# Layer-0 edge pass: building the equal-target matrix on ScalarE instead of VectorE, with a deeper ring and retuned pipeline leads

A Trainium2 kernel in raw Bass, reviewed for correctness before it was run.

## The reference

~~~python
import numpy as np
import jax
import jax.numpy as jnp
def _softmax(x, axis=-1):
    return jax.nn.softmax(x, axis=axis)
def _gelu(x):
    return jax.nn.gelu(x, approximate=True)
def _silu(x):
    return jax.nn.silu(x)
def _sigmoid(x):
    return jax.nn.sigmoid(x)
def _layernorm(x, axis=-1, eps=1e-05):
    m = jnp.mean(x, axis=axis, keepdims=True)
    v = jnp.var(x, axis=axis, keepdims=True)
    return (x - m) / jnp.sqrt(v + eps)
def _scatter_add(tgt, idx, src, axis=0):
    return tgt.at[idx].add(src)
def _segment_sum(src, seg, n):
    return jax.ops.segment_sum(src, seg, n)
kernel_name = 'mk_gnn_resnorm_d2_gnn_r8_f4b518'
def setup_inputs(seed: int=0):
    np.random.seed(seed)
    _w = jnp.asarray
    def _rec_inputs():
        import jax
        import jax.numpy as jnp
        _gk = jax.random.key(seed)
        x = -1.686e-05 + 1 * jax.random.normal(jax.random.fold_in(_gk, 1), (6250, 160), jnp.float32)
        src = jax.random.randint(jax.random.fold_in(_gk, 2), (100000,), 0, 6250, jnp.int32)
        dst = jax.random.randint(jax.random.fold_in(_gk, 3), (100000,), 0, 6250, jnp.int32)
        _o = jnp.argsort(dst, stable=True)
        src = src[_o]
        dst = dst[_o]
        edge_attr_10 = jax.random.uniform(jax.random.fold_in(_gk, 12), (100000, 10), jnp.float32, 0.0, 1)
        edge_attr_32 = 0.000196303 + 1.00016 * jax.random.normal(jax.random.fold_in(_gk, 13), (100000, 32), jnp.float32)
        edge_attr_4 = -0.000107899 + 1.00008 * jax.random.normal(jax.random.fold_in(_gk, 14), (100000, 4), jnp.float32)
        node_vec1 = -0.00915711 + 0.999674 * jax.random.normal(jax.random.fold_in(_gk, 16), (6250, 1), jnp.float32)
        return (x, src, dst, edge_attr_10, edge_attr_32, edge_attr_4, node_vec1)
    x, src, dst, edge_attr_10, edge_attr_32, edge_attr_4, node_vec1 = _rec_inputs()
    def _L0_gnn_setup():
        import jax, jax.numpy as jnp
        import numpy as np
        MUL0_N, MUL1_N = (64, 32)
        MUL0_E, MUL1_E = (8, 8)
        MUL0_H, MUL1_H = (64, 32)
        N_NODES, N_EDGES = (6250, 100000)
        D_NODE = MUL0_N + 3 * MUL1_N
        D_EDGE = MUL0_E + 3 * MUL1_E
        D_HID = MUL0_H + 3 * MUL1_H
        def _split(x, mul0, mul1):
            s = x[..., :mul0]
            v = x[..., mul0:].reshape(x.shape[0], mul1, 3)
            return (s, v)
        def fctp_messages(x, e, W1, W2, W3, W4):
            xs, xv = _split(x, MUL0_N, MUL1_N)
            es, ev = _split(e, MUL0_E, MUL1_E)
            inv_sqrt2 = 1.0 / np.sqrt(2.0)
            s1 = jnp.einsum('ea,eb,abc->ec', xs, es, W1) * (1.0 / np.sqrt(MUL0_N * MUL0_E))
            s2 = jnp.einsum('eai,ebi,abc->ec', xv, ev, W2) * (1.0 / (np.sqrt(3.0) * np.sqrt(MUL1_N * MUL1_E)))
            out_s = (s1 + s2) * inv_sqrt2
            v1 = jnp.einsum('ea,ebi,abc->eci', xs, ev, W3) * (1.0 / np.sqrt(MUL0_N * MUL1_E))
            v2 = jnp.einsum('eai,eb,abc->eci', xv, es, W4) * (1.0 / np.sqrt(MUL1_N * MUL0_E))
            out_v = (v1 + v2) * inv_sqrt2
            return jnp.concatenate([out_s, out_v.reshape(out_v.shape[0], -1)], axis=-1)
        key = jax.random.key(seed)
        ks = jax.random.split(key, 12)
        node_features = jax.random.normal(ks[0], (N_NODES, D_NODE), dtype=jnp.float32)
        edge_index = jax.random.randint(ks[1], (2, N_EDGES), 0, N_NODES, dtype=jnp.int64)
        edge_attr_tensor = jax.random.normal(ks[2], (N_EDGES, D_EDGE), dtype=jnp.float32)
        node_attr_scalar_raw = jax.random.normal(ks[3], (N_NODES, 1), dtype=jnp.float32)
        W1 = jax.random.normal(ks[4], (MUL0_N, MUL0_E, MUL0_H), dtype=jnp.float32)
        W2 = jax.random.normal(ks[5], (MUL1_N, MUL1_E, MUL0_H), dtype=jnp.float32)
        W3 = jax.random.normal(ks[6], (MUL0_N, MUL1_E, MUL1_H), dtype=jnp.float32)
        W4 = jax.random.normal(ks[7], (MUL1_N, MUL0_E, MUL1_H), dtype=jnp.float32)
        Wm = jax.random.normal(ks[8], (D_HID, D_HID), dtype=jnp.float32) / np.sqrt(D_HID)
        bm = jnp.zeros((D_HID,), dtype=jnp.float32)
        Wu = jax.random.normal(ks[9], (D_NODE + D_HID, D_NODE), dtype=jnp.float32) / np.sqrt(D_NODE + D_HID)
        bu = jnp.zeros((D_NODE,), dtype=jnp.float32)
        return {'node_features': node_features, 'edge_index': edge_index, 'edge_attr_tensor': edge_attr_tensor, 'node_attr_scalar_raw': node_attr_scalar_raw, 'W1': W1, 'W2': W2, 'W3': W3, 'W4': W4, 'Wm': Wm, 'bm': bm, 'Wu': Wu, 'bu': bu}
    _L0_gnn_all = _L0_gnn_setup()
    _L0_gnn_in = {k: v for k, v in _L0_gnn_all.items() if k in ('W1', 'W2', 'W3', 'W4', 'Wm', 'bm', 'Wu', 'bu')}
    del _L0_gnn_all
    def _L1_gnn_setup():
        import jax, jax.numpy as jnp
        import numpy as np
        N_NODES = 6250
        N_EDGES = 100000
        MUL0, MUL1 = (64, 32)
        N_BASIS, N_RADIAL = (10, 100)
        W_NUMEL = 192
        NUM_NEIGHBORS = 16.0
        INV_SQRT3 = np.float32(1.0 / np.sqrt(3.0))
        RELU_GAIN = np.float32(np.sqrt(2.0))
        FAN_L2 = np.float32(np.sqrt(MUL0 + MUL1))
        def _fctp_scalar_attr(x0, x1, a, W0, W1):
            o0 = x0 @ W0 * a * (1.0 / np.sqrt(W0.shape[0]))
            o1 = jnp.einsum('nud,uw->nwd', x1, W1) * a[..., None] * (1.0 / np.sqrt(W1.shape[0]))
            return (o0, o1)
        key = jax.random.key(seed)
        ks = jax.random.split(key, 16)
        return {'node_input': jax.random.normal(ks[0], (N_NODES, MUL0 + 3 * MUL1), jnp.float32), 'node_attr': jnp.ones((N_NODES, 1), jnp.float32), 'edge_attr': jax.random.normal(ks[1], (N_EDGES, 4), jnp.float32), 'edge_length_embedded': jax.random.uniform(ks[2], (N_EDGES, N_BASIS), dtype=jnp.float32), 'W_si0': jax.random.normal(ks[3], (MUL0, MUL0), jnp.float32), 'W_si1': jax.random.normal(ks[4], (MUL1, MUL1), jnp.float32), 'W_l1_0': jax.random.normal(ks[5], (MUL0, MUL0), jnp.float32), 'W_l1_1': jax.random.normal(ks[6], (MUL1, MUL1), jnp.float32), 'W_l2_00': jax.random.normal(ks[7], (MUL0, MUL0), jnp.float32), 'W_l2_10': jax.random.normal(ks[8], (MUL1, MUL0), jnp.float32), 'W_l2_01': jax.random.normal(ks[9], (MUL0, MUL1), jnp.float32), 'W_l2_11': jax.random.normal(ks[10], (MUL1, MUL1), jnp.float32), 'W_fc1': jax.random.normal(ks[11], (N_BASIS, N_RADIAL), jnp.float32), 'W_fc2': jax.random.normal(ks[12], (N_RADIAL, W_NUMEL), jnp.float32), 'edge_src': jax.random.randint(ks[13], (N_EDGES,), 0, N_NODES), 'edge_dst': jax.random.randint(ks[14], (N_EDGES,), 0, N_NODES)}
    _L1_gnn_all = _L1_gnn_setup()
    _L1_gnn_in = {k: v for k, v in _L1_gnn_all.items() if k in ('W_si0', 'W_si1', 'W_l1_0', 'W_l1_1', 'W_l2_00', 'W_l2_10', 'W_l2_01', 'W_l2_11', 'W_fc1', 'W_fc2')}
    del _L1_gnn_all
    return {'x': x, 'src': src, 'dst': dst, 'edge_attr_10': edge_attr_10, 'edge_attr_32': edge_attr_32, 'edge_attr_4': edge_attr_4, 'node_vec1': node_vec1, 'L0_gnn_W1': _L0_gnn_in['W1'], 'L0_gnn_W2': _L0_gnn_in['W2'], 'L0_gnn_W3': _L0_gnn_in['W3'], 'L0_gnn_W4': _L0_gnn_in['W4'], 'L0_gnn_Wm': _L0_gnn_in['Wm'], 'L0_gnn_bm': _L0_gnn_in['bm'], 'L0_gnn_Wu': _L0_gnn_in['Wu'], 'L0_gnn_bu': _L0_gnn_in['bu'], 'L1_gnn_W_si0': _L1_gnn_in['W_si0'], 'L1_gnn_W_si1': _L1_gnn_in['W_si1'], 'L1_gnn_W_l1_0': _L1_gnn_in['W_l1_0'], 'L1_gnn_W_l1_1': _L1_gnn_in['W_l1_1'], 'L1_gnn_W_l2_00': _L1_gnn_in['W_l2_00'], 'L1_gnn_W_l2_10': _L1_gnn_in['W_l2_10'], 'L1_gnn_W_l2_01': _L1_gnn_in['W_l2_01'], 'L1_gnn_W_l2_11': _L1_gnn_in['W_l2_11'], 'L1_gnn_W_fc1': _L1_gnn_in['W_fc1'], 'L1_gnn_W_fc2': _L1_gnn_in['W_fc2']}
def reference(x, src, dst, edge_attr_10, edge_attr_32, edge_attr_4, node_vec1, L0_gnn_W1, L0_gnn_W2, L0_gnn_W3, L0_gnn_W4, L0_gnn_Wm, L0_gnn_bm, L0_gnn_Wu, L0_gnn_bu, L1_gnn_W_si0, L1_gnn_W_si1, L1_gnn_W_l1_0, L1_gnn_W_l1_1, L1_gnn_W_l2_00, L1_gnn_W_l2_10, L1_gnn_W_l2_01, L1_gnn_W_l2_11, L1_gnn_W_fc1, L1_gnn_W_fc2):
    import jax
    import jax.numpy as jnp
    def _L0_gnn_ref(node_features, edge_index, edge_attr_tensor, node_attr_scalar_raw, W1, W2, W3, W4, Wm, bm, Wu, bu):
        import jax, jax.numpy as jnp
        import numpy as np
        MUL0_N, MUL1_N = (64, 32)
        MUL0_E, MUL1_E = (8, 8)
        MUL0_H, MUL1_H = (64, 32)
        N_NODES, N_EDGES = (6250, 100000)
        D_NODE = MUL0_N + 3 * MUL1_N
        D_EDGE = MUL0_E + 3 * MUL1_E
        D_HID = MUL0_H + 3 * MUL1_H
        def _split(x, mul0, mul1):
            s = x[..., :mul0]
            v = x[..., mul0:].reshape(x.shape[0], mul1, 3)
            return (s, v)
        def fctp_messages(x, e, W1, W2, W3, W4):
            xs, xv = _split(x, MUL0_N, MUL1_N)
            es, ev = _split(e, MUL0_E, MUL1_E)
            inv_sqrt2 = 1.0 / np.sqrt(2.0)
            s1 = jnp.einsum('ea,eb,abc->ec', xs, es, W1) * (1.0 / np.sqrt(MUL0_N * MUL0_E))
            s2 = jnp.einsum('eai,ebi,abc->ec', xv, ev, W2) * (1.0 / (np.sqrt(3.0) * np.sqrt(MUL1_N * MUL1_E)))
            out_s = (s1 + s2) * inv_sqrt2
            v1 = jnp.einsum('ea,ebi,abc->eci', xs, ev, W3) * (1.0 / np.sqrt(MUL0_N * MUL1_E))
            v2 = jnp.einsum('eai,eb,abc->eci', xv, es, W4) * (1.0 / np.sqrt(MUL1_N * MUL0_E))
            out_v = (v1 + v2) * inv_sqrt2
            return jnp.concatenate([out_s, out_v.reshape(out_v.shape[0], -1)], axis=-1)
        row, col = (edge_index[0], edge_index[1])
        tp = fctp_messages(node_features[col], edge_attr_tensor, W1, W2, W3, W4)
        messages = tp @ Wm + bm
        agg = jax.ops.segment_sum(messages, row, num_segments=N_NODES)
        upd = jnp.concatenate([node_features, agg], axis=-1) @ Wu + bu
        return node_features + upd
    def _L1_gnn_ref(node_input, node_attr, edge_src, edge_dst, edge_attr, edge_length_embedded, W_si0, W_si1, W_l1_0, W_l1_1, W_l2_00, W_l2_10, W_l2_01, W_l2_11, W_fc1, W_fc2):
        import jax, jax.numpy as jnp
        import numpy as np
        N_NODES = 6250
        N_EDGES = 100000
        MUL0, MUL1 = (64, 32)
        N_BASIS, N_RADIAL = (10, 100)
        W_NUMEL = 192
        NUM_NEIGHBORS = 16.0
        INV_SQRT3 = np.float32(1.0 / np.sqrt(3.0))
        RELU_GAIN = np.float32(np.sqrt(2.0))
        FAN_L2 = np.float32(np.sqrt(MUL0 + MUL1))
        def _fctp_scalar_attr(x0, x1, a, W0, W1):
            o0 = x0 @ W0 * a * (1.0 / np.sqrt(W0.shape[0]))
            o1 = jnp.einsum('nud,uw->nwd', x1, W1) * a[..., None] * (1.0 / np.sqrt(W1.shape[0]))
            return (o0, o1)
        N = node_input.shape[0]
        x0 = node_input[:, :MUL0]
        x1 = node_input[:, MUL0:].reshape(N, MUL1, 3)
        a = node_attr
        h = jax.nn.relu(edge_length_embedded @ W_fc1 * (1.0 / np.sqrt(N_BASIS))) * RELU_GAIN
        w = h @ W_fc2 * (1.0 / np.sqrt(N_RADIAL))
        w0, w1, w2, w3 = (w[:, :64], w[:, 64:128], w[:, 128:160], w[:, 160:192])
        si0, si1 = _fctp_scalar_attr(x0, x1, a, W_si0, W_si1)
        l0, l1 = _fctp_scalar_attr(x0, x1, a, W_l1_0, W_l1_1)
        y0 = l0[edge_src]
        y1 = l1[edge_src]
        e0 = edge_attr[:, :1]
        e1 = edge_attr[:, 1:4]
        m0 = w0 * y0 * e0
        m1 = (w1 * y0)[:, :, None] * e1[:, None, :]
        m2 = (w2 * e0)[:, :, None] * y1
        m3 = w3 * jnp.einsum('eud,ed->eu', y1, e1) * INV_SQRT3
        inv = np.float32(1.0 / np.sqrt(NUM_NEIGHBORS))
        s0 = jax.ops.segment_sum(m0, edge_dst, num_segments=N) * inv
        s1 = jax.ops.segment_sum(m1, edge_dst, num_segments=N) * inv
        s2 = jax.ops.segment_sum(m2, edge_dst, num_segments=N) * inv
        s3 = jax.ops.segment_sum(m3, edge_dst, num_segments=N) * inv
        o0 = (s0 @ W_l2_00 + s3 @ W_l2_10) * a / FAN_L2
        o1 = (jnp.einsum('nud,uw->nwd', s1, W_l2_01) + jnp.einsum('nud,uw->nwd', s2, W_l2_11)) * a[..., None] / FAN_L2
        out0 = si0 + 0.5 * o0
        out1 = si1 + 0.5 * o1
        return jnp.concatenate([out0, out1.reshape(N, 3 * MUL1)], axis=1)
    edge_index = jnp.stack([src, dst])
    x = _layernorm(x + _L0_gnn_ref(x, edge_index, edge_attr_32, node_vec1, L0_gnn_W1, L0_gnn_W2, L0_gnn_W3, L0_gnn_W4, L0_gnn_Wm, L0_gnn_bm, L0_gnn_Wu, L0_gnn_bu), axis=-1)
    x = _layernorm(x + _L1_gnn_ref(x, node_vec1, src, dst, edge_attr_4, edge_attr_10, L1_gnn_W_si0, L1_gnn_W_si1, L1_gnn_W_l1_0, L1_gnn_W_l1_1, L1_gnn_W_l2_00, L1_gnn_W_l2_10, L1_gnn_W_l2_01, L1_gnn_W_l2_11, L1_gnn_W_fc1, L1_gnn_W_fc2), axis=-1)
    return x
_drawn_inputs = setup_inputs
def setup_inputs(seed=0):
    import zlib
    import numpy as np
    out = dict(_drawn_inputs(seed))
    spreads = {'L0_gnn_bm': (0.0, 0.1), 'L0_gnn_bu': (0.0, 0.28)}
    factors = {}
    for name, (base, spread) in spreads.items():
        noise = np.random.default_rng([zlib.crc32(name.encode()), seed]).standard_normal(out[name].shape)
        drawn = base * np.exp(spread * noise) if base else spread * noise
        out[name] = jnp.asarray(drawn.astype(out[name].dtype))
    for name, factor in factors.items():
        out[name] = (out[name] * factor).astype(out[name].dtype)
    return out
~~~

## The kernel before

This version passed the check below.

Parts that the change does not touch are left out, as marked.

~~~python
import math
from contextlib import ExitStack
import concourse.bass as bass
from concourse import mybir
F32 = mybir.dt.float32
I32 = mybir.dt.int32
BF16 = mybir.dt.bfloat16
ALU = mybir.AluOpType
ACT = mybir.ActivationFunctionType
AX = mybir.AxisListType
P = 128
NODES, EDGES = 6250, 100000
BLOCKS = 50
NODE_ROWS = BLOCKS * P
TILES = 784
PAD_NODE = NODES
CHUNK = 16
CHUNKS = TILES // CHUNK
WINDOW = 4
SPAN = 40
FAST_BLOCKS = -(-NODES // P)
TPB = 18
BLOCK_EDGES = TPB * P
TABLE_ROWS = NODE_ROWS + P
DUMP = NODE_ROWS
S, V, D = 64, 32, 160
NB = 32
GW = NB * D
MW = D + 1
UW = 384
COPIES = 4
EPS = 1e-5
# ... lines 33 to 36 left out
class Chain:
    def __init__(self, eng, sem, base=0):
        self.eng, self.sem, self.base, self.n = eng, sem, base, 0
    def step(self, ins):
        self.n += 1
        return ins.then_inc(self.sem, 1)
    def settle(self):
        self.eng.wait_ge(self.sem, self.base + self.n)
    def link(self, ins):
        self.step(ins)
        self.settle()
def skewed(eng, tiles, unroll, *stages, at_body=None):
    most = max(lead for lead, _ in stages)
    loops = (tiles - max(most, 1)) // unroll
# ... lines 51 to 54 left out
    with eng.Fori(0, loops) as i:
        if at_body:
            at_body(i)
        for k in range(unroll):
            for lead, fn in stages:
                fn(i + (k + lead) // unroll, (k + lead) % unroll)
    for step in range(loops * unroll, tiles):
        if at_body and step % unroll == 0:
            at_body(step // unroll)
        for lead, fn in stages:
            if step + lead < tiles:
# ... lines 66 to 74 left out
def build_program(nc, t, out):
    ctx = ExitStack()
    with ctx:
        def sb(name, shape, dt=F32, where=ctx):
            return where.enter_context(nc.sbuf_tensor(name, shape, dt))
        def ps(name, shape, where=ctx):
            return where.enter_context(nc.psum_tensor(name, shape, F32))
        def sem(name, where=ctx):
            return where.enter_context(nc.semaphore(name))
        def dram(name, shape):
            return nc.dram_tensor(name, shape, F32).ap()
        v = Shared()
        v.sb, v.ps, v.sem = sb, ps, sem
        v.products = dram("products", (NODE_ROWS, GW))
        v.sums0 = [dram(f"sums0_{r}", (TABLE_ROWS, MW)) for r in range(COPIES)]
        v.sums1 = [dram(f"sums1_{r}", (TABLE_ROWS, UW)) for r in range(COPIES)]
        v.y_table = dram("y_table", (NODE_ROWS, D))
        v.block_start = nc.dram_tensor("block_start", (FAST_BLOCKS, 1), I32).ap()
        v.chunk_group = nc.dram_tensor("chunk_group", (CHUNKS + 1, 1), I32).ap()
        v.tile_slot = nc.dram_tensor("tile_slot", (1, TILES + 4), I32).ap()
        v.split_rows = nc.dram_tensor("split_rows", (2, 2, TILES * P), BF16).ap()
        v.tile_base = dram("tile_base", (CHUNKS, CHUNK))
        v.ident = sb("ident", [P, P])
        v.ones = sb("ones", [P, P])
        v.ones2 = sb("ones2", [2, P], BF16)
        v.dump_before = sb("dump_before", [P, P])
        v.w1 = sb("w1", [S, 512])
        v.w2 = sb("w2", [96, 512])
        v.w3 = sb("w3", [S, 256])
        v.w4 = sb("w4", [96, 256])
        v.wm_t = sb("wm_t", [P, 2, MW])
        v.wu_bot = sb("wu_bot", [P, 2, D])
        v.wu_s = sb("wu_s", [S, D])
        v.wu_v = sb("wu_v", [96, D])
        v.bu = sb("bu", [1, D])
        v.wmu_a = sb("wmu_a", [P, D])
        v.wmu_b = sb("wmu_b", [33, D])
        v.w_node0 = sb("w_node0", [S, 128])
        v.w_node1 = sb("w_node1", [V, 64])
        v.w_out0 = sb("w_out0", [96, S])
        v.w_out1 = sb("w_out1", [96, V])
        v.fc1 = sb("fc1", [10, 100])
        v.fc2 = sb("fc2", [100, 192])
        v.src_col = sb("src_col", [P, TILES])
        v.dst_col = sb("dst_col", [P, TILES])
        v.src_int = sb("src_int", [P, TILES], I32)
        v.dst_int = sb("dst_int", [P, TILES], I32)
        v.window_node = sb("window_node", [P, WINDOW, TILES])
        v.scattered_order = sb("scattered_order", [1, 1], I32)
        v.unblocked_order = sb("unblocked_order", [1, 1], I32)
        v.own = sb("own", [P, BLOCKS, D])
        v.moments = sb("moments", [P, BLOCKS, 2])
        v.count_row = sb("count_row", [P, P])
        v.block_base = sb("block_base", [P, FAST_BLOCKS])
        v.a_col = sb("a_col", [P, BLOCKS])
        setup_phase(nc, t, v)
        products_phase(nc, t, v)
        windows_phase(nc, t, v)
        layer0_edges(nc, t, v)
        layer0_nodes(nc, t, v)
        layer1_edges(nc, t, v)
        layer1_nodes(nc, t, v, out)
def setup_phase(nc, t, v):
    with ExitStack() as local:
        sb = lambda name, shape, dt=F32: v.sb(name, shape, dt, local)
        zeros = sb("zeros", [P, 51 * MW])
        psum = v.ps("setup_psum", [P, 2, 512], local)
        loaded = v.sem("setup_loaded", local)
# ... lines 143 to 148 left out
        with nc.Block() as block:
            @block.sync
            def _(sp):
# ... lines 152 to 171 left out
                load(v.fc2[:], t["fc2"])
                load(v.src_int[:], t["src_cols"])
                load(v.dst_int[:], t["dst_cols"])
                load(v.a_col[:], t["a_cols"])
# ... lines 176 to 180 left out
            def _(pool):
                pool.memset(v.ident[:], 0.0).then_inc(filled, 1)
                pool.memset(v.ones[:], 1.0).then_inc(filled, 1)
                pool.memset(v.ones2[:], 1.0)
                pool.iota(v.count_row[:], [[1, P]], base=0, channel_multiplier=0, allow_small_or_imprecise_dtypes=True)
                pool.iota(v.block_base[:], [[P, FAST_BLOCKS]], base=0, channel_multiplier=0, allow_small_or_imprecise_dtypes=True)
                pool.iota(v.dump_before[:], [[0, P]], base=DUMP, channel_multiplier=1,
                          allow_small_or_imprecise_dtypes=True).then_inc(filled, 1)
                pool.wait_ge(filled, 3)
                pool.affine_select(out=v.ident[:], in_=v.ident[:], compare_op=ALU.not_equal, fill=1.0,
                                   base=0, pattern=[[-1, P]], channel_multiplier=1).then_inc(filled, 1)
                pool.affine_select(out=v.dump_before[:], in_=v.dump_before[:], compare_op=ALU.is_gt, fill=0.0,
                                   base=0, pattern=[[-1, P]], channel_multiplier=1).then_inc(filled, 1)
            @block.vector
            def _(dve):
                dve.memset(zeros[:], 0.0).then_inc(zeroed, 1)
                dve.wait_ge(loaded, 16 * n_loads[0])
                dve.tensor_copy(v.src_col[:], v.src_int[:])
                dve.tensor_copy(v.dst_col[:], v.dst_int[:])
                for weight, k in ((v.w1, K1), (v.w2, K2), (v.w3, K3), (v.w4, K4),
                                (v.w_node0, 1.0 / math.sqrt(S)), (v.w_node1, 1.0 / math.sqrt(V)),
                                (v.w_out0, 0.125 / math.sqrt(96.0)), (v.w_out1, 0.125 / math.sqrt(96.0)),
                                (v.fc1, math.sqrt(2.0 / 10.0)), (v.fc2, 0.1)):
                    dve.tensor_scalar(weight[:], weight[:], k, None, ALU.mult).then_inc(scaled, 1)
                dve.wait_ge(scaled, 10)
                dve.tensor_scalar(v.fc2[:, 160:192], v.fc2[:, 160:192], 1.0 / math.sqrt(3.0), None, ALU.mult)
                dve.wait_ge(merged, 1)
                dve.tensor_copy(v.wmu_a[:], psum[:, 0, 0:D])
                dve.tensor_copy(v.wmu_b[:], psum[0:33, 1, 0:D])
            @block.tensor
            def _(pe):
                pe.wait_ge(loaded, 16 * n_loads[0])
                for m, (m0, m1) in enumerate(((0, P), (P, MW))):
                    pe.matmul(psum[0:m1 - m0, m, 0:D], v.wm_t[:, 0, m0:m1], v.wu_bot[:, 0, :], start=True, stop=False)
                    last = pe.matmul(psum[0:m1 - m0, m, 0:D], v.wm_t[0:32, 1, m0:m1], v.wu_bot[0:32, 1, :],
                                     start=False, stop=True)
                last.then_inc(merged, 1)
def products_phase(nc, t, v):
    with ExitStack() as local:
# ... lines 220 to 230 left out
        with nc.Block() as block:
# ... lines 232 to 236 left out
            def _(sp):
# ... lines 238 to 249 left out
                def landed(i, k):
                    sp.wait_ge(g_out[k], i * 16 + 16)
                    sp.sem_inc(g_free, 1)
                skewed(sp, BLOCKS, 2, (3, load), (1, store), (0, landed))
            @block.tensor
            def _(pe):
# ... lines 256 to 304 left out
def windows_phase(nc, t, v):
    with ExitStack() as local:
# ... lines 307 to 344 left out
        with nc.Block() as block:
# ... lines 346 to 370 left out
            def _(dve):
# ... lines 372 to 376 left out
                for n, (ids, mask) in enumerate(((nodes, -64), (source_grid[:], -64), (nodes, 63), (source_grid[:], 63))):
                    chain.step(dve.tensor_scalar(part_int[:, n, :], ids, mask, None, ALU.bitwise_and))
                chain.settle()
                for n in range(4):
                    dve.tensor_copy(part[:, n, :], part_int[:, n, :]).then_inc(parts_ready, 1)
# ... lines 382 to 411 left out
                for b in range(FAST_BLOCKS):
                    chain.link(dve.tensor_scalar(junk[:], v.dst_col[:], float(P * b), None, ALU.is_lt, ALU.add, accum_out=below[:, b:b + 1]))
                chain.settle()
                dve.tensor_tensor(in_block[:], below[:, 1:], below[:, 0:FAST_BLOCKS], ALU.subtract).then_inc(below_ready, 1)
                dve.wait_ge(starts_summed, 1)
# ... lines 417 to 423 left out
            def _(pe):
                pe.wait_ge(counted, 1)
                pe.matmul(violations[0:1, 0:1], chunk[:, 2:3], v.ones[0:CHUNKS, 0:1], start=True, stop=True).then_inc(violations_summed, 1)
                pe.wait_ge(below_ready, 1)
                pe.matmul(violations[0:FAST_BLOCKS, 4:5], below[:, 0:FAST_BLOCKS], v.ones[:, 0:1], start=True, stop=True)
                pe.matmul(violations[0:FAST_BLOCKS, 5:6], in_block[:], v.ones[:, 0:1], start=True, stop=True).then_inc(starts_summed, 1)
                pe.wait_ge(excess_ready, 1)
                pe.matmul(violations[0:1, 8:9], excess[:, 0:1], v.ones[0:FAST_BLOCKS, 0:1], start=True, stop=False)
                pe.matmul(violations[0:1, 8:9], fall[:, 2:3], v.ones[0:CHUNKS, 0:1], start=False, stop=True).then_inc(order_summed, 1)
def layer0_edges(nc, t, v):
    with ExitStack() as local:
        U = COPIES
        big = v.sb("big", [P, 2 * SPAN, D], F32, local)
        windows = big
        rows = [big[:, NB * k:NB * k + NB, :] for k in range(2)]
        features = [v.sb(f"features{h}", [P, 4, P], F32, local) for h in range(4)]
        id_rows = [v.sb(f"id_rows{h}", [2, 2, 4 * P], BF16, local) for h in range(4)]
        spread = v.sb("spread", [P, 4, WINDOW, P], F32, local)
        e = v.sb("e", [P, U, NB], F32, local)
        targets = v.sb("targets", [P, U, P], I32, local)
        same = v.sb("same", [P, U, P], F32, local)
        scratch = v.sb("scratch", [P, U, P], F32, local)
        dup = v.sb("dup", [P, U], F32, local)
        msg = v.sb("msg", [P, U, MW], F32, local)
        total = v.sb("total", [P, U, MW], F32, local)
        source_idx = [v.sb(f"source_idx{k}", [P, 1], I32, local) for k in range(U)]
        target_idx = [v.sb(f"target_idx{k}", [P, 1], I32, local) for k in range(8)]
        summed = [v.ps(f"summed{k}", [P, 512], local) for k in range(U)]
        p_msg, p_sum = summed[0:2], summed[2:4]
        p_node = [v.ps(f"p_node{h}", [P, 4, P], local) for h in range(2)]
        p_target = [v.ps(f"p_target{h}", [P, 4, P], local) for h in range(2)]
        ids_spread = v.sem("ids_spread", local)
        chunk_landed = v.sem("chunk_landed", local)
        chunk_ready = v.sem("chunk_ready", local)
        dve_steps = v.sem("dve_steps", local)
        built = v.sem("built", local)
        expanded = v.sem("expanded", local)
        copied = v.sem("copied", local)
        f_summed = v.sem("f_summed", local)
        f_totals = v.sem("f_totals", local)
        f_done = v.sem("f_done", local)
        edges_in = [v.sem(f"edges_in{k}", local) for k in range(U)]
        rows_in = [v.sem(f"rows_in{k}", local) for k in range(U)]
        scattered = [v.sem(f"scattered{k}", local) for k in range(U)]
        idx_ready = v.sem("idx_ready", local)
        prepared = v.sem("prepared", local)
        messages = v.sem("messages", local)
        sums_ready = v.sem("sums_ready", local)
        totals = v.sem("totals", local)
        scatter_done = v.sem("scatter_done", local)
        passed = v.sem("passed", local)
        ones_set = v.sem("ones_set", local)
        STEPS = 5
        with nc.Block() as block:
# ... lines 478 to 512 left out
            def fast_gpsimd(pool):
# ... lines 514 to 520 left out
                def landed(i, k):
                    pool.wait_ge(scattered[k % 4], i * 64 + 16 * (k // 4) + 16)
                    pool.sem_inc(f_done, 1)
                skewed(pool, TILES, CHUNK, (3, scatter), (0, landed))
            def slow_gpsimd(pool):
                pool.sem_inc(scatter_done, U)
# ... lines 527 to 533 left out
                def scatter(i, k):
                    tile = i * U + k
                    pool.wait_ge(totals, tile + 1)
                    pool.sem_inc(passed, 1)
                    pool.indirect_dma_start(v.sums0[k][:, :], bass.IndirectOffsetOnAxis(target_idx[k][:, 0:1], 0),
                                            total[:, k, :], None, compute_op=ALU.add).then_inc(scattered[k], 16)
                    pool.wait_ge(scattered[k], i * 16 + 16)
                    pool.sem_inc(scatter_done, 1)
                with pool.Fori(0, TILES // U) as i:
                    for k in range(U):
                        gather(i, k)
                        if k:
                            scatter(i, k - 1)
                    scatter(i, U - 1)
            @block.gpsimd
            def _(pool):
                choose(pool, v.scattered_order, fast_gpsimd, slow_gpsimd)
            def fast_vector(dve):
                STEPS = 2
                dve.memset(msg[:, :, D:MW], 1.0).then_inc(ones_set, 1)
                dve.wait_ge(ones_set, 1)
                dve.sem_inc(built, 16)
                def build(i, k):
                    tile, h, q = i * CHUNK + k, k // 4, k % 4
                    chain = Chain(dve, dve_steps, tile * STEPS)
                    def spread_window(j):
                        return dve.scalar_tensor_tensor(spread[:, q, j, :], p_node[h % 2][:, q, :], v.window_node[:, j, bass.ds(tile, 1)],
                                                        features[h][:, q, :], ALU.is_equal, ALU.mult)
                    dve.wait_ge(edges_in[h], i * 80 + 80)
                    dve.wait_ge(ids_spread, i * 4 + h + 1)
                    dve.wait_ge(f_summed, tile + 1)
                    chain.step(dve.tensor_scalar(same[:, q, :], p_target[h % 2][:, q, :], v.src_col[:, bass.ds(tile, 1)], None, ALU.is_equal))
                    dve.wait_ge(expanded, tile + 13)
                    spread_window(0)
                    chain.settle()
                    spread_window(1)
                    chain.step(dve.tensor_tensor_reduce(out=scratch[:, q, :], in0=same[:, q, :], in1=v.dump_before[:], scale=1.0, scalar=0.0,
                                                        op0=ALU.mult, op1=ALU.max, accum_out=dup[:, q:q + 1]))
                    spread_window(2)
                    spread_window(3)
                    dve.wait_ge(f_done, tile + 1)
                    chain.settle()
                    dve.tensor_tensor(target_idx[k % 8][:], dup[:, q:q + 1], v.src_col[:, bass.ds(tile, 1)], ALU.max).then_inc(built, 1)
                skewed(dve, TILES, CHUNK, (0, build))
            def slow_vector(dve):
                dve.memset(msg[:, :, D:MW], 1.0).then_inc(ones_set, 1)
                dve.wait_ge(ones_set, 1)
                dve.sem_inc(messages, 2)
                with dve.Fori(0, TILES // U) as i:
                    for k in range(U):
                        tile = i * U + k
                        chain = Chain(dve, prepared, tile * STEPS)
                        dve.wait_ge(scatter_done, tile + 1)
                        dve.tensor_copy(source_idx[k][:], v.dst_int[:, bass.ds(tile, 1)]).then_inc(idx_ready, 1)
                        dve.wait_ge(edges_in[k], i * 32 + 32)
                        chain.link(dve.tensor_scalar(same[:, k, :], targets[:, k, :], v.src_col[:, bass.ds(tile, 1)], None, ALU.is_equal))
                        chain.link(dve.tensor_tensor(scratch[:, k, :], same[:, k, :], v.dump_before[:], ALU.mult))
                        chain.link(dve.tensor_reduce(dup[:, k:k + 1], scratch[:, k, :], AX.X, ALU.max))
                        chain.step(dve.tensor_tensor(target_idx[k][:], dup[:, k:k + 1], v.src_col[:, bass.ds(tile, 1)], ALU.max))
                        dve.wait_ge(rows_in[k], i * 16 + 16)
                        chain.link(dve.tensor_tensor(rows[k % 2], rows[k % 2],
                                                     e[:, k, :].unsqueeze(2).broadcast_to([P, NB, D]), ALU.mult))
                        assert chain.n == STEPS
                        dve.tensor_reduce(msg[:, k, 0:D], rows[k % 2].rearrange("p b c -> p c b"), AX.X, ALU.add).then_inc(messages, 1)
            @block.vector
            def _(dve):
                choose(dve, v.scattered_order, fast_vector, slow_vector)
            def fast_tensor(pe):
                slots = [0] * CHUNK
                def load_slots(i):
                    _, slots[:] = nc.values_load_multi_w_load_instructions(
                        v.tile_slot[:, bass.ds(i * CHUNK + 4, CHUNK)], engines=(mybir.EngineType.PE,), min_val=0, max_val=2 * SPAN - WINDOW)
                def spread_ids(i, k):
                    if k % 4:
                        return
                    h = k // 4
                    pe.wait_ge(edges_in[h], i * 80 + 80)
                    pe.wait_ge(built, i * CHUNK + 4 * h + 12)
                    pe.matmul(p_node[h % 2][:].rearrange("p a b -> p (a b)"), v.ones2[:], id_rows[h][:, 0, :], start=True, stop=True)
                    pe.matmul(p_target[h % 2][:].rearrange("p a b -> p (a b)"), v.ones2[:], id_rows[h][:, 1, :], start=True, stop=True).then_inc(ids_spread, 1)
                slots[CHUNK - 1] = pe.value_load(v.tile_slot[:, 3:4], min_val=0, max_val=2 * SPAN - WINDOW)
                pe.sem_inc(expanded, CHUNK)
                pe.sem_inc(f_summed, 4)
                def expand(i, k):
                    tile, q = i * CHUNK + k, k % 4
                    slot = slots[(k - 1) % CHUNK]
                    pe.wait_ge(chunk_ready, i + 1)
                    pe.wait_ge(built, tile + 17)
                    pe.wait_ge(copied, tile + 1)
                    for j in range(WINDOW):
                        last = pe.matmul(p_msg[q % 2][:, 0:D], spread[:, q, j, :], windows[:, bass.ds(slot + j, 1), :].rearrange("p a b -> p (a b)"),
                                         start=(j == 0), stop=(j == WINDOW - 1))
                    last.then_inc(expanded, 1)
                def add_up(i, k):
                    tile, q = i * CHUNK + k, k % 4
                    pe.wait_ge(copied, tile + 3)
                    pe.wait_ge(f_totals, tile + 1)
                    pe.matmul(p_sum[q % 2][:, 0:MW], same[:, q, :], msg[:, q, :], start=True, stop=True).then_inc(f_summed, 1)
                skewed(pe, TILES, CHUNK, (5, spread_ids), (1, expand), (0, add_up), at_body=load_slots)
            def slow_tensor(pe):
                pe.sem_inc(sums_ready, U)
                with pe.Fori(0, TILES // U) as i:
                    for k in range(U):
                        tile = i * U + k
                        pe.wait_ge(messages, tile + 3)
                        pe.matmul(summed[k][:, 0:MW], same[:, k, :], msg[:, k, :], start=True, stop=True).then_inc(sums_ready, 1)
            @block.tensor
            def _(pe):
                choose(pe, v.scattered_order, fast_tensor, slow_tensor)
            def fast_scalar(act):
                act.sem_inc(copied, 2)
                act.sem_inc(f_totals, 2)
                def copy_messages(i, k):
                    tile, q = i * CHUNK + k, k % 4
                    act.wait_ge(f_summed, tile + 1)
                    act.wait_ge(expanded, tile + CHUNK + 1)
                    act.copy(msg[:, q, 0:D], p_msg[q % 2][:, 0:D]).then_inc(copied, 1)
                def copy_totals(i, k):
                    tile, q = i * CHUNK + k, k % 4
                    act.wait_ge(f_done, tile + 5)
                    act.wait_ge(f_summed, tile + 5)
                    act.copy(total[:, q, :], p_sum[q % 2][:, 0:MW]).then_inc(f_totals, 1)
                skewed(act, TILES, CHUNK, (1, copy_messages), (0, copy_totals))
            def slow_scalar(act):
                with act.Fori(0, TILES // U) as i:
                    for k in range(U):
                        tile = i * U + k
                        act.wait_ge(scatter_done, tile + 1)
                        act.wait_ge(sums_ready, tile + 5)
                        act.copy(total[:, k, :], summed[k][:, 0:MW]).then_inc(totals, 1)
            @block.scalar
            def _(act):
                choose(act, v.scattered_order, fast_scalar, slow_scalar)
def normalise(dve, act_wait, chain, raw, stats, outs, signal, passed):
    chain.link(dve.bn_stats(stats[:, 0:6], raw))
    dve.sem_inc(passed, 1)
    chain.link(dve.bn_aggr(stats[:, 6:8], stats[:, 0:6]))
    dve.tensor_scalar_add(stats[:, 8:9], stats[:, 7:8], EPS).then_inc(signal, 1)
    act_wait()
    chain.link(dve.reciprocal(stats[:, 10:11], stats[:, 9:10]))
    for out_view, in_view in outs:
        chain.step(dve.tensor_scalar(out_view, in_view, stats[:, 6:7], stats[:, 10:11], ALU.subtract, ALU.mult))
    chain.settle()
def layer0_nodes(nc, t, v):
    with ExitStack() as local:
        N = 6
        sb = lambda name, shape: [v.sb(f"{name}{k}", shape, F32, local) for k in range(N)]
        x, xs, xv = sb("n_x", [P, D]), sb("n_xs", [S, P]), sb("n_xv", [96, P])
        sums = sb("n_sums", [P, COPIES, MW])
        at_a, at_b = sb("at_a", [P, P]), sb("at_b", [33, P])
        raw, stats, xn_parts = sb("raw", [P, D]), sb("stats", [P, 12]), sb("xn_parts", [P, D])
# ... lines 685 to 707 left out
        LOADS = 3 + COPIES
        with nc.Block() as block:
            @block.sync
            def _(sp):
# ... lines 712 to 723 left out
                def landed(i, k):
                    sp.wait_ge(stores[k], i * 16 + 16)
                    sp.sem_inc(stored, 1)
                skewed(sp, BLOCKS, N, (5, load), (1, store), (0, landed))
            @block.tensor
            def _(pe):
                def turn_sums(i, k):
# ... lines 731 to 735 left out
                    for r in range(COPIES):
                        last = pe.matmul(p_sums[k % 2][0:33, 1, :], sums[k][:, r, P:MW], v.ident[:], start=(r == 0), stop=(r == COPIES - 1))
                    last.then_inc(sums_full, 1)
                    pe.wait_ge(raw_chain, b * 3 + 1)
                    pe.matmul(p_h[k % 2][:], xs[k][:], v.wu_s[:], start=True, stop=False)
                    pe.matmul(p_h[k % 2][:], xv[k][:], v.wu_v[:], start=False, stop=False)
                    pe.matmul(p_h[k % 2][:], v.ones[0:1, :], v.bu[:], start=False, stop=False)
                def update(i, k):
                    pe.wait_ge(sums_turned, i * N + k + 3)
# ... lines 745 to 755 left out
                def outputs(i, k):
# ... lines 757 to 762 left out
                    last.then_inc(outs_full, 1)
                skewed(pe, BLOCKS, N, (3, turn_sums), (2, update), (1, turn_xn), (0, outputs))
            @block.scalar
            def _(act):
# ... lines 767 to 775 left out
                def copy_xn(i, k):
                    act.wait_ge(xn_full, i * N + k + 1)
                    act.copy(xn_s[k][:], p_xn[k % 2][0:S, 0, :])
                    act.copy(xn_v[k][:], p_xn[k % 2][0:V, 1:4, :]).then_inc(xn_turned, 1)
                skewed(act, BLOCKS, N, (3, copy_sums), (2, root), (1, copy_xn))
            @block.vector
            def _(dve):
# ... lines 783 to 793 left out
                def norm(i, k):
# ... lines 795 to 797 left out
                    chain.link(dve.reciprocal(stats[k][:, 10:11], stats[k][:, 9:10]))
                    mean, scale = stats[k][:, 6:7], stats[k][:, 10:11]
                    chain.step(dve.tensor_scalar(xn_parts[k][:, 0:S], raw[k][:, 0:S], mean, scale, ALU.subtract, ALU.mult))
                    chain.step(dve.tensor_scalar(xn_parts[k][:, S:D].rearrange("p (i c) -> p i c", i=3),
                                                 raw[k][:, S:D].rearrange("p (c i) -> p i c", i=3), mean, scale, ALU.subtract, ALU.mult))
                    chain.settle()
                    dve.sem_inc(xn_ready, 1)
                def finish(i, k):
# ... lines 806 to 814 left out
                    dve.scalar_tensor_tensor(own[:, S:D].rearrange("p (c i) -> p i c", i=3), parts[:, :, V:64], a,
                                             xn_parts[k][:, S:D].rearrange("p (i c) -> p i c", i=3), ALU.mult, ALU.add).then_inc(outs_ready, 1)
                skewed(dve, BLOCKS, N, (1, norm), (2, measure), (0, finish))
def layer1_edges(nc, t, v):
    with ExitStack() as local:
        U = COPIES
# ... lines 821 to 823 left out
        targets = v.sb("e_targets", [P, U, P], I32, local)
        same = v.sb("e_same", [P, U, P], F32, local)
        scratch = v.sb("e_scratch", [P, U, P], F32, local)
        dup = v.sb("e_dup", [P, U], F32, local)
        hidden = v.sb("hidden", [100, U, P], F32, local)
        R = 6
# ... lines 830 to 847 left out
        dot = v.sb("dot", [P, U, 3, V], F32, local)
        msg = v.sb("e_msg", [P, U, 4, 96], F32, local)
        total = v.sb("e_total", [P, U, UW], F32, local)
        source_idx = [v.sb(f"e_source_idx{k}", [P, 1], I32, local) for k in range(U)]
        target_idx = [v.sb(f"e_target_idx{k}", [P, 1], I32, local) for k in range(U)]
        p_hid = [v.ps(f"p_hid{k}", [P, 512], local) for k in range(2)]
        p_w = [v.ps(f"p_w{k}", [P, 512], local) for k in range(2)]
        p_sum = [v.ps(f"p_sum{k}", [P, 512], local) for k in range(4)]
        p_bhid, p_trans, p_rad, p_acc, p_res = p_hid[0], p_hid[1], p_w, p_sum[0:2], p_sum[2]
        y_in = [v.sem(f"y_in{k}", local) for k in range(R)]
# ... lines 858 to 887 left out
        CLEARS = 16 * COPIES * (TABLE_ROWS // P // 3)
        STEPS = 5
        BODY = 2 * TPB
        ALL = FAST_BLOCKS * TPB
        HIDES = 6
        HC = BLOCK_EDGES // HIDES
# ... lines 894 to 898 left out
        with nc.Block() as block:
# ... lines 900 to 911 left out
            def slow_sync(sp):
                sp.wait_ge(zeroed, 1)
                for r in range(COPIES):
                    for h in range(TABLE_ROWS // P // 3):
                        sp.dma_start(v.sums1[r].rearrange("(p a) d -> p (a d)", p=P)[:, h * 3 * UW:(h + 1) * 3 * UW],
                                     msg[:, 0:3, :, :].rearrange("p a g c -> p (a g c)")).then_inc(cleared, 16)
                with sp.Fori(0, TILES // U) as i:
                    for k in range(U):
# ... lines 920 to 958 left out
            def fast_vector(dve):
                STEPS = 4
                dve.sem_inc(parts_dve, 2)
                dve.sem_inc(end_dve, 6)
                def prepare(i, k):
# ... lines 964 to 970 left out
                    dve.wait_ge(added, tile + BODY - R + 1)
                    dve.tensor_scalar(f_hot[:, k % R, :], v.count_row[:], b_column[q][:, j:j + 1], None, ALU.is_equal).then_inc(hots, 1)
                def weigh(i, k, between):
                    q, j, r, tile = k // TPB, k % TPB, k % R, i * BODY + k
# ... lines 975 to 1013 left out
            def slow_vector(dve):
                dve.memset(msg[:], 0.0).then_inc(zeroed, 1)
                dve.wait_ge(cleared, CLEARS)
                dve.sem_inc(parts_dve, 2)
                def prepare(i, k):
# ... lines 1019 to 1023 left out
                    chain.link(dve.tensor_scalar(same[:, k, :], targets[:, k, :], v.dst_col[:, bass.ds(tile, 1)], None, ALU.is_equal))
                    dve.tensor_copy(source_idx[k][:], v.src_int[:, bass.ds(tile, 1)]).then_inc(idx_ready, 1)
                    chain.link(dve.tensor_tensor_reduce(out=scratch[:, k, :], in0=same[:, k, :], in1=v.dump_before[:], scale=1.0, scalar=0.0,
                                                        op0=ALU.mult, op1=ALU.max, accum_out=dup[:, k:k + 1]))
                    chain.step(dve.tensor_tensor(target_idx[k][:], dup[:, k:k + 1], v.dst_col[:, bass.ds(tile, 1)], ALU.max))
                def weigh(i, k):
# ... lines 1030 to 1042 left out
                    chain.link(dve.scalar_tensor_tensor(dot[:, k, 2, :], y1[:, 2, :], attr[:, k, 3:4], dot[:, k, 1, :], ALU.mult, ALU.add))
                    dve.tensor_tensor(msg[:, k, 0, S:96], dot[:, k, 2, :], w[:, 160:192], ALU.mult).then_inc(parts_dve, 1)
                    assert chain.n == STEPS, chain.n
                skewed(dve, TILES, U, (1, prepare), (0, weigh))
# ... lines 1047 to 1049 left out
            def fast_tensor(pe):
# ... lines 1051 to 1059 left out
                def radial(i, k):
# ... lines 1061 to 1063 left out
                    pe.matmul(p_rad[k % 2][:, 0:192], b_hidden[q][:, j::TPB], v.fc2[:], start=True, stop=True).then_inc(rad_full, 1)
                def add_up(i, k):
                    q, j, r, tile = k // TPB, k % TPB, k % R, i * BODY + k
                    pe.wait_ge(hots, tile + 1)
# ... lines 1068 to 1087 left out
            def slow_tensor(pe):
# ... lines 1089 to 1093 left out
                def radial(i, k):
# ... lines 1095 to 1097 left out
                    pe.matmul(p_w[k % 2][:, 0:192], hidden[:, k, :], v.fc2[:], start=True, stop=True).then_inc(rad_full, 1)
                def add_up(i, k):
                    tile = i * U + k
                    pe.wait_ge(prep_chain, tile * 3 + 3)
                    pe.wait_ge(parts_act, tile + 1)
                    pe.wait_ge(parts_dve, tile + 3)
                    pe.matmul(p_sum[k][:, 0:UW], same[:, k, :], msg[:, k, :, :].rearrange("p g c -> p (g c)"), start=True, stop=True).then_inc(sums_ready, 1)
                skewed(pe, TILES, U, (2, hide), (1, radial), (0, add_up))
            @block.tensor
            def _(pe):
                choose(pe, v.unblocked_order, fast_tensor, slow_tensor)
            def fast_scalar(act):
                act.sem_inc(hid_done, 1)
                act.sem_inc(end_act, 4)
                def rectify(i, k):
# ... lines 1113 to 1115 left out
                    act.wait_ge(hid_full, i * 2 * HIDES + q * HIDES + c + 1)
                    act.activation(b_hidden[q][:, c * HC:(c + 1) * HC], p_bhid[0:100, 0:HC], ACT.Relu).then_inc(hid_done, 1)
                def weigh(i, k):
                    q, j, r, tile = k // TPB, k % TPB, k % R, i * BODY + k
# ... lines 1120 to 1132 left out
            def slow_scalar(act):
                act.sem_inc(hidden_ready, 2)
                def rectify(i, k):
                    tile = i * U + k
                    act.wait_ge(hidden_psum, tile + 1)
                    act.wait_ge(sums_ready, tile + 1)
                    act.activation(hidden[:, k, :], p_hid[k % 2][0:100, 0:P], ACT.Relu).then_inc(hidden_ready, 1)
                def weigh(i, k):
                    tile = i * U + k
# ... lines 1142 to 1145 left out
                    last.then_inc(parts_act, 1)
                def copy_totals(i, k):
                    tile = i * U + k
                    act.wait_ge(scatter_done, tile + 1)
                    act.wait_ge(sums_ready, tile + 5)
                    act.copy(total[:, k, :], p_sum[k][:, 0:UW]).then_inc(totals, 1)
                skewed(act, TILES, U, (3, rectify), (1, weigh), (0, copy_totals))
            @block.scalar
            def _(act):
                choose(act, v.unblocked_order, fast_scalar, slow_scalar)
def layer1_nodes(nc, t, v, out):
    with ExitStack() as local:
# ... lines 1158 to 1171 left out
        STEPS = 6
        LOADS = COPIES
        FULL = NODES // P
        PARTS = [(b, min(b + 12, FULL)) for b in range(0, FULL, 12)]
# ... lines 1176 to 1180 left out
        with nc.Block() as block:
# ... lines 1182 to 1246 left out
            def fast_vector(dve):
                dve.tensor_scalar_add(variance[:], v.moments[:, 0:FAST_BLOCKS, 1], EPS).then_inc(spread_ready, 1)
                dve.wait_ge(root_ready, 1)
                dve.reciprocal(scale[:], deviation[:]).then_inc(passed, 1)
                dve.wait_ge(passed, 1)
                for part, (b0, b1) in enumerate(PARTS):
# ... lines 1253 to 1275 left out
def kernel(**inputs):
# ... lines 1277 to 1286 left out
    EP = TILES * P
    EB = EP + BLOCK_EDGES
# ... lines 1289 to 1315 left out
    t = {k[3:]: nc.dram_tensor(k, w.shape, mybir.dt.from_np(w.dtype), kind="ExternalInput").ap() for k, w in arrays.items()}
    out = nc.dram_tensor("out_0", (NODES, D), F32, kind="ExternalOutput").ap()
# ... lines 1318 to 1320 left out
~~~

## The change

In the fast path of the layer-0 edge phase, VectorE carries most of the per-tile work, so the 128×128 equal-target comparison moves to ScalarE. Node ids are exact integers, so equality is computed as `Relu(1 - 2*|target - source|)` in two activations, using a precomputed negated id column `minus_src` as the bias. `same` grows from four to eight slots so that ScalarE can run five tiles ahead. The initial credit of `f_summed`, the waits that use it and the lead of `spread_ids` are adjusted to match.

~~~diff
--- before.py
+++ after.py
@@ -114,8 +114,9 @@
         v.w_out0 = sb("w_out0", [96, S])
         v.w_out1 = sb("w_out1", [96, V])
         v.fc1 = sb("fc1", [10, 100])
         v.fc2 = sb("fc2", [100, 192])
+        v.minus_src = sb("minus_src", [P, TILES])
         v.src_col = sb("src_col", [P, TILES])
         v.dst_col = sb("dst_col", [P, TILES])
         v.src_int = sb("src_int", [P, TILES], I32)
         v.dst_int = sb("dst_int", [P, TILES], I32)
@@ -195,8 +196,9 @@
             def _(dve):
                 dve.memset(zeros[:], 0.0).then_inc(zeroed, 1)
                 dve.wait_ge(loaded, 16 * n_loads[0])
                 dve.tensor_copy(v.src_col[:], v.src_int[:])
+                dve.tensor_scalar(v.minus_src[:], v.src_int[:], -1.0, None, ALU.mult)
                 dve.tensor_copy(v.dst_col[:], v.dst_int[:])
                 for weight, k in ((v.w1, K1), (v.w2, K2), (v.w3, K3), (v.w4, K4),
                                 (v.w_node0, 1.0 / math.sqrt(S)), (v.w_node1, 1.0 / math.sqrt(V)),
                                 (v.w_out0, 0.125 / math.sqrt(96.0)), (v.w_out1, 0.125 / math.sqrt(96.0)),
@@ -440,9 +442,10 @@
         id_rows = [v.sb(f"id_rows{h}", [2, 2, 4 * P], BF16, local) for h in range(4)]
         spread = v.sb("spread", [P, 4, WINDOW, P], F32, local)
         e = v.sb("e", [P, U, NB], F32, local)
         targets = v.sb("targets", [P, U, P], I32, local)
-        same = v.sb("same", [P, U, P], F32, local)
+        same = v.sb("same", [P, 8, P], F32, local)
+        apart = v.sb("apart", [P, U, P], F32, local)
         scratch = v.sb("scratch", [P, U, P], F32, local)
         dup = v.sb("dup", [P, U], F32, local)
         msg = v.sb("msg", [P, U, MW], F32, local)
         total = v.sb("total", [P, U, MW], F32, local)
@@ -455,8 +458,9 @@
         ids_spread = v.sem("ids_spread", local)
         chunk_landed = v.sem("chunk_landed", local)
         chunk_ready = v.sem("chunk_ready", local)
         dve_steps = v.sem("dve_steps", local)
+        sames = v.sem("sames", local)
         built = v.sem("built", local)
         expanded = v.sem("expanded", local)
         copied = v.sem("copied", local)
         f_summed = v.sem("f_summed", local)
@@ -548,9 +552,9 @@
             @block.gpsimd
             def _(pool):
                 choose(pool, v.scattered_order, fast_gpsimd, slow_gpsimd)
             def fast_vector(dve):
-                STEPS = 2
+                STEPS = 1
                 dve.memset(msg[:, :, D:MW], 1.0).then_inc(ones_set, 1)
                 dve.wait_ge(ones_set, 1)
                 dve.sem_inc(built, 16)
                 def build(i, k):
@@ -560,15 +564,13 @@
                         return dve.scalar_tensor_tensor(spread[:, q, j, :], p_node[h % 2][:, q, :], v.window_node[:, j, bass.ds(tile, 1)],
                                                         features[h][:, q, :], ALU.is_equal, ALU.mult)
                     dve.wait_ge(edges_in[h], i * 80 + 80)
                     dve.wait_ge(ids_spread, i * 4 + h + 1)
-                    dve.wait_ge(f_summed, tile + 1)
-                    chain.step(dve.tensor_scalar(same[:, q, :], p_target[h % 2][:, q, :], v.src_col[:, bass.ds(tile, 1)], None, ALU.is_equal))
                     dve.wait_ge(expanded, tile + 13)
                     spread_window(0)
-                    chain.settle()
+                    dve.wait_ge(sames, tile * 2 + 2)
                     spread_window(1)
-                    chain.step(dve.tensor_tensor_reduce(out=scratch[:, q, :], in0=same[:, q, :], in1=v.dump_before[:], scale=1.0, scalar=0.0,
+                    chain.step(dve.tensor_tensor_reduce(out=scratch[:, q, :], in0=same[:, k % 8, :], in1=v.dump_before[:], scale=1.0, scalar=0.0,
                                                         op0=ALU.mult, op1=ALU.max, accum_out=dup[:, q:q + 1]))
                     spread_window(2)
                     spread_window(3)
                     dve.wait_ge(f_done, tile + 1)
@@ -612,9 +614,9 @@
                     pe.matmul(p_node[h % 2][:].rearrange("p a b -> p (a b)"), v.ones2[:], id_rows[h][:, 0, :], start=True, stop=True)
                     pe.matmul(p_target[h % 2][:].rearrange("p a b -> p (a b)"), v.ones2[:], id_rows[h][:, 1, :], start=True, stop=True).then_inc(ids_spread, 1)
                 slots[CHUNK - 1] = pe.value_load(v.tile_slot[:, 3:4], min_val=0, max_val=2 * SPAN - WINDOW)
                 pe.sem_inc(expanded, CHUNK)
-                pe.sem_inc(f_summed, 4)
+                pe.sem_inc(f_summed, 8)
                 def expand(i, k):
                     tile, q = i * CHUNK + k, k % 4
                     slot = slots[(k - 1) % CHUNK]
                     pe.wait_ge(chunk_ready, i + 1)
@@ -627,10 +629,10 @@
                 def add_up(i, k):
                     tile, q = i * CHUNK + k, k % 4
                     pe.wait_ge(copied, tile + 3)
                     pe.wait_ge(f_totals, tile + 1)
-                    pe.matmul(p_sum[q % 2][:, 0:MW], same[:, q, :], msg[:, q, :], start=True, stop=True).then_inc(f_summed, 1)
-                skewed(pe, TILES, CHUNK, (5, spread_ids), (1, expand), (0, add_up), at_body=load_slots)
+                    pe.matmul(p_sum[q % 2][:, 0:MW], same[:, k % 8, :], msg[:, q, :], start=True, stop=True).then_inc(f_summed, 1)
+                skewed(pe, TILES, CHUNK, (6, spread_ids), (1, expand), (0, add_up), at_body=load_slots)
             def slow_tensor(pe):
                 pe.sem_inc(sums_ready, U)
                 with pe.Fori(0, TILES // U) as i:
                     for k in range(U):
@@ -642,19 +644,26 @@
                 choose(pe, v.scattered_order, fast_tensor, slow_tensor)
             def fast_scalar(act):
                 act.sem_inc(copied, 2)
                 act.sem_inc(f_totals, 2)
+                def compare(i, k):
+                    tile, h, q = i * CHUNK + k, k // 4, k % 4
+                    act.wait_ge(ids_spread, i * 4 + h + 1)
+                    act.wait_ge(f_summed, tile + 1)
+                    act.activation(apart[:, q, :], p_target[h % 2][:, q, :], ACT.Abs, bias=v.minus_src[:, bass.ds(tile, 1)]).then_inc(sames, 1)
+                    act.wait_ge(sames, tile * 2 + 1)
+                    act.activation(same[:, k % 8, :], apart[:, q, :], ACT.Relu, bias=v.ones[:, 0:1], scale=-2.0).then_inc(sames, 1)
                 def copy_messages(i, k):
                     tile, q = i * CHUNK + k, k % 4
-                    act.wait_ge(f_summed, tile + 1)
+                    act.wait_ge(f_summed, tile + 5)
                     act.wait_ge(expanded, tile + CHUNK + 1)
                     act.copy(msg[:, q, 0:D], p_msg[q % 2][:, 0:D]).then_inc(copied, 1)
                 def copy_totals(i, k):
                     tile, q = i * CHUNK + k, k % 4
                     act.wait_ge(f_done, tile + 5)
-                    act.wait_ge(f_summed, tile + 5)
+                    act.wait_ge(f_summed, tile + 9)
                     act.copy(total[:, q, :], p_sum[q % 2][:, 0:MW]).then_inc(f_totals, 1)
-                skewed(act, TILES, CHUNK, (1, copy_messages), (0, copy_totals))
+                skewed(act, TILES, CHUNK, (5, compare), (1, copy_messages), (0, copy_totals))
             def slow_scalar(act):
                 with act.Fori(0, TILES // U) as i:
                     for k in range(U):
                         tile = i * U + k
~~~

## The check

The check is the build for the chip, then a run in the instruction-level simulator with its race detector on. The run must end, and the outputs must be finite and agree with the reference within bounds. The ways it can end:

A. it passes
B. a data race: two accesses to the same memory (SBUF, PSUM or DRAM) that nothing orders, a PSUM bank conflict among them
C. a semaphore race: a wait that different increments can meet, or an increment or clear that is not ordered with a wait and can change what the wait sees
D. deadlock or hang: instructions wait on each other for ever, whether the build finds the cycle, the simulator stops, or the run times out
E. NaN or inf turns up in an output or on the way
F. wrong values: finite, but they differ from the reference by more than the check allows
G. a read of memory that was never written or still holds another tile's data, or an access out of bounds
H. the build refuses the kernel: no space, an operand or instruction that the hardware rules do not allow, or a check of the builder such as low-precision accumulation
I. the chip stops the program with an error

## The review, before the run

**Numerics.** `p_target` is a two-row bf16 sum of a multiple of 64 and a remainder below 64, so ids up to 6250 are exact in fp32. `minus_src` is the int32 id times -1.0, also exact. `Abs` gives 0 or at least 1. `Relu` with `scale=-2.0` and bias `v.ones[:, 0:1]` then gives exactly 1 or 0. `minus_src` is written in full during setup, in the same block and manner as `src_col`.

**`same`, eight slots.**
- ScalarE writes slot `k % 8`. 784 tiles in bodies of 16 keep `k % 8` equal to tile % 8.
- `act.wait_ge(f_summed, tile + 1)` with a start of 8 requires add_up(tile-8), the last PE reader of that slot.
- VectorE's reduce of tile-8 is also finished: add_up(tile-8) waited on `copied`, which waited on `expanded`, which waited on `built`.
- VectorE reads after `sames >= tile*2+2`.
- PE reads after `copied >= tile+3`, which needs `copy_messages(tile)`, issued on ScalarE after `compare(tile)`.

**`f_summed` re-basing.** `copy_messages` needs 8+n ≥ tile+5, so add_up(tile-4), as before. `copy_totals` needs 8+n ≥ tile+9, so add_up(tile), as before. VectorE drops its wait, whose only purpose was the reuse of `same`.

**`sames`.** Only ScalarE increments it. The wait for 2·tile+1 needs every increment issued so far. VectorE's wait for 2·tile+2 relies on ScalarE completing in order, which the skill's PSUM page supports by calling its queue strict FIFO; `copied` already relies on the same thing.

**`apart`, four slots.** Abs(tile) overwrites what Relu(tile-4) read. The wait inside compare(tile-3) already required Relu(tile-4).

**PSUM.** Four `summed`, two `p_node` and two `p_target` tensors of 2 KiB fill exactly eight banks. ScalarE reads `p_target` while VectorE reads `p_node`, so the banks differ. `spread_ids` rewrites group h's banks after `built >= i*CHUNK + 4*h + 12`. With the start of 16, that means build(16i+4h-5), the last tile of group h-2. Each build waited on `sames`, so the ScalarE reads of the old contents are ordered too.

**VectorE scratch.** `dup` and `scratch` reuse is covered by `expanded >= tile+13`, which means expand(tile-4), hence build(tile-4). `STEPS = 1` matches the single chained step.

**Deadlock.**
- PE step s runs spread_ids(s+6), expand(s+1), add_up(s). It needs build(s+1) from VectorE, and `copy_messages(s)` and `copy_totals(s-2)`, both from ScalarE steps ≤ s-1.
- build(s+1) needs compare(s+1), from ScalarE step s-4, and expand(s-3).
- ScalarE step s runs compare(s+5), whose ids come from PE step ≤ s-1. It then runs `copy_messages(s+1)` and `copy_totals(s)`, fed by PE step s.
- No edge points forward. In the prologue, spread_ids(0) and spread_ids(4) need `built` 12 and 16, which the initial 16 meets. compare(0..4) needs only those two groups.
- Both engines run 48 loop bodies ((784-6)//16 and (784-5)//16), and the tail covers 768 to 783.

**Space.** Layer-0 edges gain 2048 bytes for `same`, 2048 for `apart` and 3136 for `minus_src`. By sum this phase holds about 170 KB per partition, below the roughly 208 KiB usable that the skill's SBUF page gives. `minus_src` also lives through the other phases; their listings are partial, but 3 KB is unlikely to tip them.

**Least trusted.** The activation with a register-indexed bias, `bias=v.minus_src[:, bass.ds(tile, 1)]`, is the first. VectorE already takes such pointer scalars, and the skill's activation-table page allows a per-partition SBUF bias for any function. The second is the hidden sync and gpsimd code, should it wait on `f_summed` or `dve_steps` with the old counts. The visible uses are all consistent.

Chances: A 85%, B 4%, C 2%, D 3%, E 0.5%, F 1.5%, G 0.5%, H 3%, I 0.5%.

Forecast: A

## The result

The version passed the check.

## Which parts matter

Each of these was run through the same check:

- the change without its part at lines 564 to 570 (from `dve.wait_ge(f_summed, tile + 1)`) of the kernel before: failed with a data race ("PsumBankConflict: PSUM bank conflict (core 0): DVE READ(p_target0) and the earlier Activation READ(p_target0) both use PSUM bank 6, partitions 0-31, and nothing orders them: the earlier instruction is Activation instruction #201 and engine DVE is only synchronized with Activation instructions through #200. Two engines may not access one 2048-byte PSUM bank within the same 32-partition quadrant at the same time, reads included and whether or not their bytes overlap (here partitions 0-127 on Activation and 0-127 on DVE): the bank is one single-ported RAM p")
- the change without its part at lines 616 to 632 (from `pe.sem_inc(f_summed, 4)`) of the kernel before: deadlocked ("DeadlockException: Deadlock detected! / simulate(): machine quiescent with 7 timeline(s) still parked — deadlock: /   core 0 I-11020: parked on SemWait { wait: SyncWait { sync_type: semaphore, id: 134, ant_name: Some("built"), wait_mode: sem_ge_reg, wait_value: None, wait_reg: Some("SP_tmp_697") }, receive_overhead_ns: 0 }")
- the change without its part at lines 646 to 656 (from `def copy_messages(i, k):`) of the kernel before: deadlocked ("DeadlockException: Deadlock detected! / simulate(): machine quiescent with 6 timeline(s) still parked — deadlock: /   core 0 I-10715: parked on SemWait { wait: SyncWait { sync_type: semaphore, id: 134, ant_name: Some("built"), wait_mode: sem_ge_reg, wait_value: None, wait_reg: Some("SP_tmp_683") }, receive_overhead_ns: 0 }")

## Why

**What moved.** The equal-target comparison moves from VectorE to ScalarE. In the new version only ScalarE reads `p_target` and only VectorE reads `p_node`. Each of these tensors fills one 2 KiB bank.

**PSUM banks.** VectorE takes the finished matrix from SBUF after `dve.wait_ge(sames, tile * 2 + 2)`. PE rewrites the two banks of group h after `pe.wait_ge(built, i * CHUNK + 4 * h + 12)`. Counting the initial 16, this means build(16i+4h-5), the last tile of group h-2. That build had waited for the tile's second activation, so ScalarE's read of the old ids is over too.

The run without the VectorE part shows the near miss. VectorE kept its `tensor_scalar` on `p_target` while ScalarE also read it. The run failed with "DVE READ(p_target0) and the earlier Activation READ(p_target0) both use PSUM bank 6, partitions 0-31, and nothing orders them". Two reads were enough.

**Eight slots of `same`.** `pe.sem_inc(f_summed, 8)` together with `act.wait_ge(f_summed, tile + 1)` lets compare(tile) write only after add_up(tile-8). PE and VectorE both index with `k % 8`, and CHUNK = 16 keeps that equal to tile % 8. With four slots under the credit of 8, compare(tile) could overwrite a slot that add_up(tile-4) still needs (not run).

**The other users of `f_summed`.** The larger credit shifts these two thresholds by four.
- `copy_messages` waits for `tile + 5`, so 8+n gives add_up(tile-4), the last reader of that `msg` slot.
- `copy_totals` waits for `tile + 9`, which gives add_up(tile) itself. Left at `tile + 5`, it could copy `p_sum` before that sum was written (not run alone).

**Without the PE part.** `f_summed` starts at 4.
- On ScalarE, the wait of `copy_messages(0)` for 5 comes before its copy, which increments `copied`. compare(4), which is listed ahead of it at the same step, waits for 5 as well.
- On PE, the wait of add_up(0) for `copied` 3 comes before its matmul, which increments `f_summed`.
- `copied` starts at 2, so PE waits for `copy_messages(0)`. ScalarE waits for add_up(0). That is a cycle, and the run deadlocked.

**Without the ScalarE part.** Nothing increments `sames`. In build(0), VectorE issues `spread_window(0)` and then waits for `sames` 2, ahead of the instruction that would increment `built`. On PE, the wait of expand(0) for `built` 17 comes before its matmuls. PE waits for VectorE, and VectorE waits for an increment that no engine holds. The run deadlocked.

**Numerics.** Ids are exact integers in fp32, so `Abs` gives 0 or at least 1. `Relu` with `scale=-2.0` and bias 1 gives 1 or 0. The outputs agreed with the reference.

**Not settled.** Both deadlock messages print a wait on `built` held in a register named `SP_tmp_…`, and the sync-engine code is left out. The cycle and the missing increment above are worked out from the printed lines, not read from the messages. The first run names one bank conflict; whether the two writers of `same` would also have raced there was not reported. The step of the `spread_ids` lead from 5 to 6 was not run alone. Nor were `STEPS = 1` and the size of `apart`.

## On a chip

No run on a chip is shown. The comparison now needs `Abs` followed by `Relu` to return exactly 0 or 1; the Trainium skill's page "ScalarE: Activation LUTs" lists both with a table budget of 1 ULP, so a pass in the simulator does not by itself prove bit-exact ones on silicon, and the product with `dump_before` feeds an integer row index.

## The review in hindsight

The forecast was right. The deciding step was counting every wait on `f_summed` again from the new credit of 8: "`copy_messages` needs 8+n ≥ tile+5, so add_up(tile-4), as before. `copy_totals` needs 8+n ≥ tile+9, so add_up(tile), as before." The deadlock without the PE part, which also undid the slot index and the lead but which the printed lines trace to the credit of 4, fits this: the credit and the thresholds belong together.

The PSUM step also named the right property: "ScalarE reads `p_target` while VectorE reads `p_node`, so the banks differ." The run without the VectorE part fails on exactly that.

Its least trusted place, the activation with a register-indexed bias, built and ran. The remaining doubt about the left-out sync and gpsimd code was reasonable, and the pass closes it for this check.

## What to carry to other kernels

When a stage moves to another engine, check that the old engine no longer touches the same PSUM bank, or that something orders the two engines there: unordered reads by two engines in one quadrant of a bank are a conflict even when nothing is written. When a semaphore's initial credit changes, count every wait on it again, because one waiter left on a different base can close a cycle. When a consumer gains a wait on a new semaphore, find the instruction that increments it; without one, the pipeline stops at the first wait above the semaphore's initial value.
